# A change to a kernel

A Trainium2 kernel in raw Bass. Each change is traced through the code before it is run; then its result is given, and at the end why.

## The inputs

From the reference program:

~~~python
kernel_name = 'mk_vit_tower_cls_d4_tok_img768_r4_22caa5'
~~~

The reference program's inputs, by name, type and shape:

~~~text
x: float32 [64, 3, 84, 84]
cls_tok: float32 [1, 1, 192]
L0_tok_conv_w: float32 [192, 3, 16, 16]
L0_tok_conv_b: float32 [192]
L0_tok_pos_table: float32 [1024, 192]
L0_attn_qA: float32 [192, 48]
L0_attn_qB: float32 [48, 192]
L0_attn_kA: float32 [192, 48]
L0_attn_kB: float32 [48, 192]
L0_attn_vA: float32 [192, 48]
L0_attn_vB: float32 [48, 192]
L0_attn_o_w: float32 [192, 192]
L0_ffn_gate_w: float32 [192, 32]
L0_ffn_gate_b: float32 [32]
L0_ffn_w1: float32 [32, 192, 768]
L0_ffn_b1: float32 [32, 768]
L0_ffn_w2: float32 [32, 768, 192]
L0_ffn_b2: float32 [32, 192]
L1_attn_qkv_w: float32 [2304, 192]
L1_attn_proj_w: float32 [192, 768]
L1_attn_proj_b: float32 [192]
L1_attn_tab_kv: float32 [30, 64]
L1_attn_tab_kh: float32 [30, 64]
L1_attn_tab_vv: float32 [30, 64]
L1_attn_tab_vh: float32 [30, 64]
L1_ffn_Wg: float32 [192, 8]
L1_ffn_W1: float32 [8, 192, 768]
L1_ffn_b1: float32 [8, 768]
L1_ffn_W2: float32 [8, 768, 192]
L1_ffn_b2: float32 [8, 192]
L2_attn_qkv_w: float32 [576, 192]
L2_attn_proj_w: float32 [192, 192]
L2_attn_proj_b: float32 [192]
L2_attn_rand_matrix: float32 [12, 16, 32]
L2_ffn_ln1_g: float32 [192]
L2_ffn_ln1_b: float32 [192]
L2_ffn_in_w: float32 [576, 192]
L2_ffn_in_b: float32 [576]
L2_ffn_out_w: float32 [192, 192]
L2_ffn_out_b: float32 [192]
L2_ffn_mlp_w1: float32 [192, 768]
L2_ffn_mlp_b1: float32 [768]
L2_ffn_mlp_w2: float32 [768, 192]
L2_ffn_mlp_b2: float32 [192]
L2_ffn_ln2_g: float32 [192]
L2_ffn_ln2_b: float32 [192]
L2_ffn_gate_w: float32 [4, 192]
L2_ffn_gate_b: float32 [4]
L2_ffn_exp_w1: float32 [4, 192, 768]
L2_ffn_exp_b1: float32 [4, 768]
L2_ffn_exp_w2: float32 [4, 768, 192]
L2_ffn_exp_b2: float32 [4, 192]
L3_attn_Wq: float32 [192, 192]
L3_attn_bq: float32 [192]
L3_attn_Wk: float32 [192, 192]
L3_attn_bk: float32 [192]
L3_attn_Wv: float32 [192, 192]
L3_attn_bv: float32 [192]
L3_attn_Wo: float32 [192, 192]
L3_attn_bo: float32 [192]
L3_ffn_g1: float32 [192]
L3_ffn_b1: float32 [192]
L3_ffn_g2: float32 [192]
L3_ffn_b2: float32 [192]
L3_ffn_Wr: float32 [192]
L3_ffn_br: float32 []
L3_ffn_Wq: float32 [192, 192]
L3_ffn_bq: float32 [192]
L3_ffn_Wk: float32 [192, 192]
L3_ffn_bk: float32 [192]
L3_ffn_Wv: float32 [192, 192]
L3_ffn_bv: float32 [192]
L3_ffn_Wo: float32 [192, 192]
L3_ffn_bo: float32 [192]
L3_ffn_Wm: float32 [192, 192]
L3_ffn_bm: float32 [192]
L3_ffn_W1: float32 [192, 768]
L3_ffn_bf1: float32 [768]
L3_ffn_W2: float32 [768, 192]
L3_ffn_bf2: float32 [192]
~~~

## The kernel

This version passes the check below. Parts that the changes do not touch are left out, as marked.

~~~python
import numpy as np
import concourse.bass as bass
from concourse import mybir
from contextlib import ExitStack
F32 = mybir.dt.float32
F32R = mybir.dt.float32r
I32 = mybir.dt.int32
ALU = mybir.AluOpType
ACT = mybir.ActivationFunctionType
AX = mybir.AxisListType
D = 192
DA = 128
DB = D - DA
IMG, SLOT = 64, 26
SIDE = 5
TOK = IMG * SLOT
TILES = TOK // 128
HID = 768
HC = HID // 128
PIX = 768
# ... lines 21 to 26 stand in the diff
class Signal:
    def __init__(self, sem, at):
        self.sem, self.at = sem, at
class Attention:
    def __init__(self, dram, kind, H, d, G, qk, qcol, vcol, C, dve_steps, scale=1.0, bias=None, vb=None, ob=None,
                 no=2, R=96, NC=2, low_rank=False, mix=False):
        self.dram, self.kind, self.H, self.d, self.G = dram, kind, H, d, G
        self.qk, self.qcol, self.vcol, self.C, self.dve_steps = qk, qcol, vcol, C, dve_steps
        self.scale, self.bias, self.vb, self.ob, self.no = scale, bias, vb, ob, no
        self.no_q = 4 if kind == "performer" else NC
        self.R, self.NC, self.HCH, self.low_rank, self.mix = R, NC, H // NC, low_rank, mix
class Columns:
    def __init__(self, spec):
        self.at, self.n = {}, 0
        for name, width in spec:
            self.at[name] = (self.n, width)
            self.n += width
    def __getitem__(self, name):
        a, w = self.at[name]
        return slice(a, a + w)
    def lo(self, name):
# ... lines 48 to 54 stand in the diff
                     ("ln_L2f1", 4), ("ln_L2f2", 4), ("ln_L3f1", 4), ("ln_L3f2", 4),
                     ("L0_g", 64), ("L1_g", 16), ("L2_g", 8), ("L3_r", 4),
                     ("L0_b2", D), ("L1_b2", D), ("L2e_b2", D),
                     ("rand", 2 * D), ("tabk", 40), ("tabv", 64)])
ROW_COLS = Columns([("ones", 128), ("L0_gb", 32), ("L1_gb", 8), ("L2_gb", 4),
                    ("L3_br", 2), ("L2m_b2", D), ("L3_b2", D),
                    ("L3_bo", D), ("L3_bm", D)])
def vit_tower(nc, a, out, stop=99):
    ctx = ExitStack()
    def sb(name, shape, dt=F32, scope=None):
        return (scope or ctx).enter_context(nc.sbuf_tensor(name, shape, dt))
    def pb(name):
        return ctx.enter_context(nc.psum_tensor(name, [128, 512], F32))
    signals = {}
    def signal(name, start=START):
        signals[name] = Signal(ctx.enter_context(nc.semaphore(name)), start)
        return signals[name]
    with ctx:
        h_tok = sb("h_tok", [128, TILES, D])
        y_tok = sb("y_tok", [128, TILES, D])
        n_tok = sb("n_tok", [128, TILES, D])
# ... lines 76 to 80 left out
        shp = sb("shp", [128, SHAPE_COLS.n])
        dat = sb("dat", [128, DATA_COLS.n])
        row = sb("row", [1, ROW_COLS.n])
        gate = sb("gate", [128, TILES, 32])
        gate_t = feat[0:32, 1, :]
        gsc = feat[:, 0, :].rearrange("p (k n) -> p k n", k=4)
# ... lines 87 to 89 left out
        sml = sb("sml", [128, 160])
# ... lines 91 to 98 left out
        w2 = [sb(f"w2_{j}", [128, HC, 2 * D], F32R, ex) for j in range(2)]
# ... lines 100 to 118 left out
        at = ExitStack()
# ... lines 120 to 131 left out
        v_x = sb("v_x", [128, 2 * 1536 + 128], scope=at)
        z_t = [sb(f"z_t{j}", [128, 12, SLOT], scope=at) for j in range(2)]
        p_t = [sb(f"p_t{j}", [128, 12, 32], scope=at) for j in range(2)]
        p_x = [sb(f"p_x{j}", [128, 12, 32], scope=at) for j in range(2)]
        o_f = sb("o_f", [128, 2 * 6 * 208], scope=at)
        m12 = sb("m12", [128, 4, 12], scope=at)
        rel = [sb(f"rel{j}", [128, 12, 20], scope=at) for j in range(2)]
        bits = sb("bits", [128, 12, SLOT], scope=at)
# ... lines 140 to 145 stand in the diff
                 "w_in0", "w_in1", "w_split", "h_full", "h_act", "h_split", "y_full", "y_used", "att_in",
                 "job_full", "job_used", "staged", "bd_zero", "bd_full", "bd_low", "qk_ready", "s_full", "s_used", "z_full", "p_full",
# ... lines 148 to 153 stand in the diff
        def base(**adds):
            b = {k: signals[k].at for k in adds}
            for k, v in adds.items():
                signals[k].at += v
            return b
        def hold(eng):
            eng.sem_inc(s["holds"].sem, 1)
        def chain(eng, sig, n):
            def link(ins):
                ins.then_inc(sig.sem, 1)
                n[0] += 1
                eng.wait_ge(sig.sem, n[0])
            return link
# ... lines 167 to 175 left out
        def preload(func):
            c = 156 + (ACT.Sqrt, ACT.Exp).index(func) if func in (ACT.Sqrt, ACT.Exp) else 158
            nc.scalar.activation(sml[:, c:c + 1], shp[:, 0:1], func)
        def bc(ap, shape):
            return ap.to_broadcast(shape)
        def conv_phase():
            b = base(job_full=TILES, job_used=TILES)
            def tensor(pe):
# ... lines 184 to 188 left out
                def bias(t):
# ... lines 190 to 203 left out
            def vector(dve):
                dve.wait_ge(s["consts_in"].sem, 16 * CONSTS)
                for t in range(TILES):
                    dve.wait_ge(s["job_full"].sem, b["job_full"] + t + 1)
                    nc.vector.tensor_tensor(h_tok[:, t, :], bank[t % 8][:, 0:D], tok0[:, t, :],
                                            ALU.add).then_inc(s["job_used"].sem, 1)
            phases.append(dict(tensor=tensor, vector=vector))
        def norm_phase(src, dst, *others):
            b = base(dve_step=2 * TILES + 2, act_step=1, scale_full=1)
            ON_DVE = 7
            def vector(dve):
# ... lines 215 to 220 left out
                nc.vector.tensor_scalar(rstd[:, 0, :], mv[:, :, 1], LN_EPS, None,
                                        ALU.add).then_inc(s["dve_step"].sem, 1)
# ... lines 223 to 225 left out
                nc.vector.scalar_tensor_tensor(rstd[:, 3, :], mv[:, :, 0], -1.0, rstd[:, 2, :], ALU.mult,
                                               ALU.mult).then_inc(s["scale_full"].sem, 1)
# ... lines 228 to 230 left out
            def scalar(act):
                preload(ACT.Sqrt)
                act.wait_ge(s["dve_step"].sem, b["dve_step"] + 2 * TILES + 1)
                nc.scalar.activation(rstd[:, 1, :], rstd[:, 0, :], ACT.Sqrt).then_inc(s["act_step"].sem, 1)
                act.wait_ge(s["scale_full"].sem, b["scale_full"] + 1)
                for t in range(ON_DVE, TILES):
                    nc.scalar.activation(dst[:, t, :], src[:, t, :], ACT.Identity, bias=rstd[:, 3, t:t + 1],
                                         scale=rstd[:, 2, t:t + 1])
            phases.append(beside(dict(vector=vector, scalar=scalar), *others))
        def transpose_b(o, x):
            ident = shp[:, SHAPE_COLS["ident"]]
            nc.tensor.transpose(o, x[:, DB:D], ident)
            return nc.tensor.transpose(o[0:DB, :], x[:, DA:D], ident)
        TBLK = [(0, 2), (2, 4), (6, 4), (10, 3)]
        def features_phase(src, *others, ln=None, norm_of=None):
            b = base(t_full=4, t_used=4, dve_step=2 * TILES + 4, root=4, normed=4, hi_full=4, scale_full=4, lo_full=4, hi_step=8 if ln else 0)
            ident = shp[:, SHAPE_COLS["ident"]]
            def banks(i, n):
                return bank[2 * i][:, 0:128 * n], bank[2 * i + 1][:, 0:128 * n]
            def tensor(pe):
                for i, (t0, n) in enumerate(TBLK):
                    if norm_of is not None:
                        pe.wait_ge(s["normed"].sem, b["normed"] + i + 1)
                    pa, pbk = banks(i, n)
                    for j in range(n):
                        y = src[:, t0 + j, :]
                        nc.tensor.transpose(pa[:, 128 * j:128 * j + 128], y[:, 0:DA], ident)
                        ins = transpose_b(pbk[:, 128 * j:128 * j + 128], y)
                    ins.then_inc(s["t_full"].sem, 1)
            def scalar(act):
                def root(i):
                    t0, n = TBLK[i]
                    act.wait_ge(s["dve_step"].sem, b["dve_step"] + 2 * (t0 + n) + i + 1)
                    nc.scalar.activation(rstd[:, 1, t0:t0 + n], rstd[:, 0, t0:t0 + n], ACT.Sqrt)\
                        .then_inc(s["root"].sem, 1)
                def normalise(i):
                    t0, n = TBLK[i]
                    act.wait_ge(s["scale_full"].sem, b["scale_full"] + i + 1)
                    for t in range(t0, t0 + n):
                        ins = nc.scalar.activation(src[:, t, :], norm_of[:, t, :], ACT.Identity,
                                                   bias=rstd[:, 3, t:t + 1], scale=rstd[:, 2, t:t + 1])
                    ins.then_inc(s["normed"].sem, 1)
                def high(i):
                    t0, n = TBLK[i]
# ... lines 275 to 301 left out
            def vector(dve):
                def statistics(i):
                    t0, n = TBLK[i]
                    first = b["dve_step"] + 2 * t0 + i
                    for t in range(t0, t0 + n):
                        nc.vector.bn_stats(stats[:, t, :], norm_of[:, t, :]).then_inc(s["dve_step"].sem, 1)
                    for t in range(t0, t0 + n):
                        dve.wait_ge(s["dve_step"].sem, first + t - t0 + 1)
# ... lines 310 to 313 left out
                def scales(i):
                    t0, n = TBLK[i]
# ... lines 316 to 353 left out
        def gates(E, g_col, gb_col, kind):
            steps = {"softmax": 8, "top1": 12, "top2": 24}[kind]
# ... lines 356 to 375 left out
                        ins = nc.tensor.matmul(o, row[0:1, ROW_COLS["ones"]], row[0:1, ROW_COLS[gb_col]],
                                               start=False, stop=True)
                ins.then_inc(s["job_full"].sem, 1)
            def turn(pe):
                pe.wait_ge(s["job_full"].sem, b["job_full"] + 6)
                for t in range(TILES):
                    if t >= 3:
                        pe.wait_ge(s["t_used"].sem, b["t_used"] + t - 2)
                    nc.tensor.transpose(bank[1 + t % 3][0:E, 0:128], gate[:, t, 0:E],
                                        shp[:, SHAPE_COLS["ident"]]).then_inc(s["t_full"].sem, 1)
                pe.wait_ge(s["t_used"].sem, b["t_used"] + TILES)
# ... lines 387 to 402 left out
            def vector(dve):
# ... lines 404 to 420 left out
                if kind != "top2":
# ... lines 422 to 425 left out
                    inv = bc(sml[:, 32:32 + TILES].unsqueeze(2), n3)
# ... lines 427 to 455 left out
        def expert_weights(E, dram, after):
            b = base(w_split=4 * E, w_in0=16 * ((E + 1) // 2), w_in1=16 * (E // 2))
            def sync(sp):
                sp.wait_ge(s[after[0]].sem, after[1])
                for e in range(min(E, 2)):
                    sp.dma_start(raw[e][:, :], dram[e]).then_inc((s["w_in0"], s["w_in1"])[e].sem, 16)
            def gpsimd(pool):
                split_weights(pool, b, 0, 0, 0)
            return dict(sync=sync), dict(gpsimd=gpsimd), b
        def split_weights(pool, b, e, j, i, before_low=None):
# ... lines 466 to 471 left out
            nc.gpsimd.tensor_copy(w2[j][:, :, 0:D], r2).then_inc(s["w_split"].sem, 1)
# ... lines 473 to 475 left out
            nc.gpsimd.tensor_tensor(w1_lo[j][:, :, :], r1, w1_hi[j][:, :, :].bitcast(F32),
                                    ALU.subtract).then_inc(s["w_split"].sem, 1)
            pool.wait_ge(s["w_split"].sem, b["w_split"] + 4 * e + 2)
            nc.gpsimd.tensor_tensor(w2[j][:, :, D:2 * D], r2, w2[j][:, :, 0:D].bitcast(F32),
                                    ALU.subtract).then_inc(s["w_split"].sem, 1)
        def experts_phase(E, dram, b1_col, b2_col, res, func, weights, gating=None):
# ... lines 482 to 495 left out
            def sync(sp):
                if E > 2:
                    with sp.Fori(0, E // 2 - 1) as i:
                        for j in range(2):
                            sp.wait_ge(s["w_split"].sem, b["w_split"] + 4 * (2 * i + j + 1))
                            sp.dma_start(raw[j][:, :], dram[bass.ds(2 * i + j + 2, 1)]
                                         .rearrange("o p n -> p (o n)")).then_inc(w_in[j].sem, 16)
            def gpsimd(pool):
                def next_weights(e, j, i):
                    pool.wait_ge(s["h_split"].sem, b["h_split"] + 24 * e + 12)
                    def before_low():
                        pool.wait_ge(s["h_split"].sem, b["h_split"] + 24 * e + 24)
                        hold(pool)
                    split_weights(pool, b, e + 1, j, i, before_low)
                if E > 1:
                    next_weights(0, 1, 0)
                    with pool.Fori(0, E // 2 - 1) as i:
                        for j in range(2):
                            next_weights(2 * i + 1 + j, j, i + 1)
            def tensor(pe):
                if gating:
                    gating["tensor"][0](pe)
                def second_biases():
                    if gating:
                        gating["tensor"][1](pe)
                    for t in range(TILES):
# ... lines 522 to 527 left out
                        nc.tensor.matmul(bank[t % 4][:, 0:D], l, r, start=True, stop=True)\
                            .then_inc(s["y_full"].sem, 1)
                def up(e, j, k):
                    t0, nt = BLOCKS[k]
                    c = slice(128 * t0, 128 * (t0 + nt))
                    for m in range(HC):
                        n = 24 * e + 6 * k + m
                        pe.wait_ge(s["h_act"].sem, b["h_act"] + n - 3)
                        o = bank[4 + (6 * k + m) % 4][:, 0:128 * nt]
                        mc = slice(128 * m, 128 * m + 128)
                        five(o, [w1_hi[j][:, 0, mc], w1_hi[j][:, 1, mc]],
                             [w1_lo[j][:, 0, mc], w1_lo[j][:, 1, mc]],
                             xa_hi[:, c], xa_lo[:, c], xb[:, c], True).then_inc(s["h_full"].sem, 1)
                def down(e, j, k):
                    t0, nt = BLOCKS[k]
                    for t in range(nt):
# ... lines 544 to 546 left out
                        pe.wait_ge(s["y_used"].sem, b["y_used"] + n - (3 if t0 + t else 0))
# ... lines 548 to 554 left out
                        ins.then_inc(s["y_full"].sem, 1)
# ... lines 556 to 565 left out
            def scalar(act):
# ... lines 567 to 569 left out
                def body(e, j, i):
                    for k, (t0, nt) in enumerate(BLOCKS):
                        for m in range(HC):
# ... lines 573 to 575 left out
                            col = DATA_COLS.lo(b1_col) + m
                            hold(act)
                            bias = dat[:, col:col + 1] if E == 1 else dat[:, bass.ds(HC * e + col, 1)]
                            nc.scalar.activation(hid[(6 * k + m) % 3][:, 0:128 * nt],
                                                 bank[4 + (6 * k + m) % 4][:, 0:128 * nt], func,
                                                 bias=bias).then_inc(s["h_act"].sem, 1)
# ... lines 582 to 584 left out
            def vector(dve):
                if gating:
                    gating["vector"](dve)
                def add_second_biases():
                    for t in range(TILES):
                        dve.wait_ge(s["y_full"].sem, b["y_full"] + t + 1)
                        nc.vector.tensor_tensor(res[:, t, :], bank[t % 4][:, 0:D], res[:, t, :],
                                                ALU.add).then_inc(s["y_used"].sem, 1)
                def split(e, j, k):
                    t0, nt = BLOCKS[k]
# ... lines 595 to 597 left out
                    if not (is_first(e) and k == 0):
                        dve.wait_ge(s["y_full"].sem, b["y_full"] + prev)
                    for m in range(HC):
# ... lines 601 to 606 left out
                        nc.vector.tensor_tensor(hid_lo[k % 2][:, m, 0:w], h,
                                                hid_hi[k % 2][:, m, 0:w].bitcast(F32),
                                                ALU.subtract).then_inc(s["h_split"].sem, 1)
                def gather(e, j, k):
                    t0, nt = BLOCKS[k]
                    for t in range(t0, t0 + nt):
                        n = TILES * (e + 1) + t
                        dve.wait_ge(s["y_full"].sem, b["y_full"] + n + 1)
                        o = bank[t % 4]
                        g = 1.0 if E == 1 else gate[:, t, bass.ds(e, 1)]
                        nc.vector.scalar_tensor_tensor(res[:, t, :], o[:, 0:D], g, res[:, t, :], ALU.mult,
                                                       ALU.add).then_inc(s["dve_step"].sem, 1)
                        done_splits = 6 * min(k + 2, 4)
                        dve.wait_ge(s["dve_step"].sem, b["dve_step"] + STEPS * e + done_splits + t + 1)
                        nc.vector.scalar_tensor_tensor(res[:, t, :], o[:, D:2 * D], g, res[:, t, :], ALU.mult,
                                                       ALU.add).then_inc(s["y_used"].sem, 1)
                def body(e, j, i):
                    split(e, j, 0)
                    if is_first(e):
                        add_second_biases()
                    for k in range(1, 4):
                        split(e, j, k)
# ... lines 629 to 634 stand in the diff
            v = x[:, :, :].rearrange("p t d -> p (t d)")
            q = y_tok[:, :, :].rearrange("p t d -> p (t d)")
            top, one, sc, inv = (sml[:, 150 + j:151 + j] for j in range(4))
            def tensor(pe):
                pe.wait_ge(s["dve_step"].sem, b["dve_step"] + 1)
                nc.tensor.transpose(bank[0][0:1, 0:128], top, shp[:, SHAPE_COLS["ident"]])\
                    .then_inc(s["t_full"].sem, 1)
                pe.wait_ge(s["dve_step"].sem, b["dve_step"] + 4)
                nc.tensor.matmul(bank[1][:, 0:1], row[0:1, ROW_COLS["ones"]], one[0:1, :], start=True, stop=True)\
                    .then_inc(s["job_full"].sem, 1)
# ... lines 645 to 661 left out
        def route_phase():
            KEEP = max(1, int(round(0.15 * SLOT)))
            b = base(dve_step=9 + 4 * 2 + 4 * 4, job_full=4 + 12, job_used=4 + 12, bridge=112)
            turn_d = nc.dram_tensor("turn", (3, TOK), F32).ap()
# ... lines 666 to 674 left out
            def sync(sp):
                sp.wait_ge(s["phase_done"].sem, 3 * ROUTE[0])
                sp.dma_start(k_x[0:IMG, 1800:1800 + SLOT * SLOT], a["earlier"]).then_inc(s["bridge"].sem, 16)
                sp.wait_ge(s["job_used"].sem, b["job_used"] + 4)
                sp.dma_start(turn_d[0:1, :], s_row).then_inc(s["bridge"].sem, 16)
                sp.wait_ge(s["bridge"].sem, b["bridge"] + 32)
                sp.dma_start(s26, by_image(0)).then_inc(s["bridge"].sem, 16)
                sp.wait_ge(s["dve_step"].sem, b["dve_step"] + 9)
                sp.dma_start(by_image(1), w26).then_inc(s["bridge"].sem, 16)
                sp.dma_start(by_image(2), m26).then_inc(s["bridge"].sem, 16)
                sp.wait_ge(s["bridge"].sem, b["bridge"] + 80)
                sp.dma_start(w_row, turn_d[1:2, :]).then_inc(s["bridge"].sem, 16)
                sp.dma_start(m_row, turn_d[2:3, :]).then_inc(s["bridge"].sem, 16)
# ... lines 688 to 699 left out
                    nc.tensor.matmul(bank[4 + x % 4][:, 0:NJ], row[0:1, ROW_COLS["ones"]],
                                     src[:, NJ * j:NJ * (j + 1)], start=True, stop=True).then_inc(s["job_full"].sem, 1)
            def scalar(act):
                for j in range(4):
                    act.wait_ge(s["job_full"].sem, b["job_full"] + j + 1)
                    nc.scalar.activation(s_row[:, NJ * j:NJ * (j + 1)], bank[j][0:1, 0:NJ], ACT.Sigmoid,
                                         bias=row[0:1, ROW_COLS.lo("L3_br"):ROW_COLS.lo("L3_br") + 1])\
                        .then_inc(s["job_used"].sem, 1)
            def vector(dve):
# ... lines 709 to 731 left out
                for x in range(12):
# ... lines 733 to 737 left out
                    if r == 0:
                        nc.vector.tensor_tensor(o_f[:, 0:NJ], feat[:, 0, c], p, ALU.mult)
                        link(nc.vector.tensor_tensor(o_f[:, NJ:2 * NJ], feat[:, 1, c], p, ALU.mult))
                        nc.vector.tensor_reduce(pool[:, :, mc], o_f[:, 0:2 * NJ].rearrange(
                            "p (c m t) -> p c m t", c=2, t=SLOT), AX.X, ALU.add).then_inc(s["job_used"].sem, 1)
# ... lines 743 to 763 left out
                for _ in range(8):
                    dve.sem_inc(s["dve_step"].sem, 1)
# ... lines 766 to 772 left out
            def vector(dve):
                nc.vector.tensor_tensor(dst[:, :, :], dst[:, :, :], src[:, :, :], ALU.add)
            phases.append(dict(vector=vector))
        def attention_weights(cfg, after):
# ... lines 777 to 783 left out
            def sync(sp):
                sp.wait_ge(s["phase_done"].sem, 3 * after)
                if low_rank:
                    sp.dma_start(low[:, :], a[cfg.dram + "_low"]).then_inc(s["att_in"].sem, 16)
                    sp.dma_start(wp_raw[:, 2 * cfg.C:cols], a[cfg.dram]).then_inc(s["att_in"].sem, 16)
                else:
                    sp.dma_start(wp_raw[:, 0:cols], a[cfg.dram]).then_inc(s["att_in"].sem, 16)
# ... lines 791 to 804 left out
            def scalar(act):
                for m in range(5 if low_rank else 0):
                    for k in range(2):
                        n = 2 * m + k
                        act.wait_ge(s["job_full"].sem, b["job_full"] + n + 1)
                        c = k * cfg.C + D * m
                        nc.scalar.activation(wp_raw[:, c:c + D], bank[n % 4][:, 0:D], ACT.Identity)\
                            .then_inc(s["job_used"].sem, 1)
                act.wait_ge(s["att_in"].sem, b["att_in"] + (32 if low_rank else 16))
                if low_rank:
                    act.wait_ge(s["job_used"].sem, b["job_used"] + 10)
                nc.scalar.activation(wp_hi[:, 0:cols], wp_raw[:, 0:cols], ACT.Identity)\
                    .then_inc(s["att_hi"].sem, 1)
            def gpsimd(pool):
                for m in pads[:-2] + pads[-1:]:
                    nc.gpsimd.memset(m.bitcast(F32) if m.dtype == F32R else m, 0.0)
                pool.wait_ge(s["att_hi"].sem, b["att_hi"] + 1)
                nc.gpsimd.tensor_tensor(wp_lo[:, 0:cols], wp_raw[:, 0:cols], wp_hi[:, 0:cols].bitcast(F32),
                                        ALU.subtract).then_inc(s["pool_step"].sem, 1)
                pool.wait_ge(s["pool_step"].sem, b["pool_step"] + 1)
                nc.gpsimd.memset(pads[-2], 0.0).then_inc(s["att_ready"].sem, 1)
            return dict(sync=sync, tensor=tensor, scalar=scalar, gpsimd=gpsimd)
        def attention(cfg, res, *others):
# ... lines 828 to 934 left out
                        pool.wait_ge(s["av_full"].sem, b["av_full"] + halves * (t - 1))
# ... lines 936 to 948 left out
            def tensor(pe):
# ... lines 950 to 1015 left out
                        ins.then_inc(s["av_full"].sem, 1)
# ... lines 1017 to 1065 left out
                def add_back(i, g):
                    used("out", i, 1)
                    ident = shp[:, SHAPE_COLS["ident"]]
# ... lines 1069 to 1093 left out
            def scalar(act):
# ... lines 1095 to 1099 left out
                def projections(i, ys):
                    if cfg.kind != "performer":
                        act.wait_ge(s["k_done"].sem, b["k_done"] + i)
                    for y in ys:
# ... lines 1104 to 1112 left out
                        if cfg.bias:
                            col = DATA_COLS.lo(cfg.bias + {"q": "_qb", "k": "_kb"}[kind]) + c
# ... lines 1115 to 1136 left out
                            act.wait_ge(s["av_full"].sem, b["av_full"] + halves * (t - 1))
# ... lines 1138 to 1152 left out
                        act.wait_ge(s["av_full"].sem, b["av_full"] + halves * (t - 1))
# ... lines 1154 to 1170 left out
                def values(i, g):
# ... lines 1172 to 1176 left out
                    for v in range(halves):
                        act.wait_ge(s["av_full"].sem, b["av_full"] + halves * t + v + 1)
                        src = bank[av_banks[(halves * t + v) % NA]][:, 0:104 * m].rearrange("p (c n) -> p c n", c=m)
                        dst = o4[:, v * m:v * m + m, g, :]
                        if cfg.vb:
                            for c in range(no):
                                col = DATA_COLS.lo(cfg.vb) + c
                                ins = nc.scalar.activation(dst[:, c], src[:, c], ACT.Identity,
                                                           bias=dat[:, col:col + 1])
# ... lines 1186 to 1188 left out
                def project_out(i):
                    for k in range(2):
                        o = job("out", i, k)[:, 0:n]
                        dst = feat[:, k, n * i:n * i + n]
                        if cfg.ob:
                            col = DATA_COLS.lo(cfg.ob) + k
# ... lines 1195 to 1218 left out
            def vector(dve):
# ... lines 1220 to 1224 left out
                def link(ins):
                    tick(ins)
                    dve.wait_ge(s["it_dve"].sem, done[0])
                def spread(i):
# ... lines 1229 to 1239 left out
                    for c in range(NC):
                        last = ("fk", i, c) if cfg.kind == "performer" else ("qk", i, qk.index(("k", c)))
# ... lines 1242 to 1252 left out
                def shift(t, g):
# ... lines 1254 to 1263 left out
                    if cfg.kind == "log2":
                        link(nc.vector.tensor_reduce(mx, sc, AX.X, ALU.max))
                        link(nc.vector.tensor_scalar(mx, mx, LOG2E, None, ALU.mult))
                        nc.vector.scalar_tensor_tensor(z, sc, LOG2E, bc(mx.unsqueeze(2), n3), ALU.mult,
                                                       ALU.subtract).then_inc(s["s_used"].sem, 1)
# ... lines 1269 to 1277 left out
                    if cfg.kind == "causal":
                        mask = shp[:, SHAPE_COLS["causal"]].unsqueeze(1).to_broadcast(n3)
                        nc.vector.tensor_tensor(z, sc, mask, ALU.add).then_inc(s["s_used"].sem, 1)
                        dve.wait_ge(s["s_used"].sem, b["s_used"] + t + 1)
                        src = z
                    if cfg.kind == "rel":
# ... lines 1284 to 1305 left out
                        nc.vector.tensor_tensor(z4, s4, rel_u[:, 0, :, :].unsqueeze(3).to_broadcast(g4),
                                                ALU.add).then_inc(s["s_used"].sem, 1)
# ... lines 1308 to 1375 left out
                def add_back(i, g):
                    for y in added_back(i, g):
                        dve.wait_ge(s["t_full"].sem, b["t_full"] + y + 1)
                        nc.vector.tensor_tensor(res[:, y, :], bank[back_banks[y % NB]][:, 0:D], res[:, y, :],
                                                ALU.add).then_inc(s["t_used"].sem, 1)
# ... lines 1381 to 1401 left out
                    lambda x: 96 * x, 4 * D, 5 * D, 25, scale=32 ** -0.5, low_rank=True)
        l1 = Attention("L1_att", "rel", 12, 64, 2, [(k, c) for k in ("q", "k") for c in range(6)],
                    lambda x: 128 * x, 12 * 128, 18 * 128, 65, scale=0.125, ob="L1_ob", no=6, R=128, NC=6)
        l2a = Attention("L2_att", "performer", dve_steps=17, ob="L2a_ob", NC=4, **std)
        l2f = Attention("L2_fat", "softmax", dve_steps=17, scale=0.25, bias="L2f", vb="L2f_vb", ob="L2f_ob", **std)
        l3a = Attention("L3_att", "log2", dve_steps=25, bias="L3a", vb="L3a_vb", ob="L3a_ob", **std)
        l3f = Attention("L3_fat", "softmax", dve_steps=19, scale=0.25, bias="L3f", vb="L3f_vb", ob="L3f_ob", mix=True,
# ... lines 1409 to 1414 stand in the diff
        attention(l0, h_tok, load)
        features_phase(n_tok, split, norm_of=h_tok)
# ... lines 1417 to 1427 stand in the diff
        features_phase(n_tok, ln="ln_L2f1", norm_of=y_tok)
        load, split, w = expert_weights(1, a["L2_mlp"], scores_done())
        attention(l2f, y_tok, load)
        features_phase(y_tok, split)
        experts_phase(1, a["L2_mlp"], "L2m_b1", "L2m_b2", y_tok, ACT.Gelu, w)
        load, split, w = expert_weights(4, a["L2_exp"], ("phase_done", 3 * len(phases)))
        features_phase(n_tok, load, split, ln="ln_L2f2", norm_of=y_tok)
# ... lines 1435 to 1442 left out
        features_phase(n_tok, ln="ln_L3f1", norm_of=y_tok)
# ... lines 1444 to 1446 left out
        load, split, w = expert_weights(1, a["L3_mlp"], scores_done())
        attention(l3f, y_tok, load)
        features_phase(n_tok, split, ln="ln_L3f2", norm_of=y_tok)
# ... lines 1450 to 1457 left out
        def run(eng, kind):
            for n, ph in enumerate(phases):
                if kind in ph:
                    ph[kind](eng)
                if kind != "gpsimd":
                    eng.drain().then_inc(s["phase_done"].sem, 1)
                eng.wait_ge(s["phase_done"].sem, 3 * (n + 1))
        @block.sync
        def _(sp):
            for dst, src in ((conv_w[:, :, :], a["conv_w"]), (conv_row[:, :], a["conv_row"])):
                sp.dma_start(dst, src).then_inc(s["conv_in"].sem, 16)
            for c in range(PIX // 128):
# ... lines 1470 to 1475 stand in the diff
            sp.wait_ge(s["phase_done"].sem, 3 * len(phases))
            sp.dma_start(out, h_tok[:, :, :]).then_inc(s["out_done"].sem, 16)
            sp.wait_ge(s["out_done"].sem, 16)
        @block.gpsimd
        def _(pool):
            for n in started:
                pool.sem_inc(signals[n].sem, START)
# ... lines 1483 to 1498 left out
def shape_pack():
# ... lines 1500 to 1505 left out
    inv = 1.0 / 10000.0 ** (np.arange(0, 32, 2, dtype=np.float32) / 32)
# ... lines 1507 to 1526 left out
def expert_pack(w1, w2):
    E = w1.shape[0]
    o = np.zeros((E, 128, RAW), w1.dtype)
    v = o[:, :, :2 * HID].reshape(E, 128, 2, HID)
    v[:, :, 0] = w1[:, :DA]
    v[:, :DB, 1] = w1[:, DA:]
    v[:, DB:, 1] = w1[:, DA:]
# ... lines 1534 to 1539 stand in the diff
    g = {k: np.asarray(v) for k, v in i.items()}
    f = np.float32
    dat = np.zeros((128, DATA_COLS.n), f)
    row = np.zeros((1, ROW_COLS.n), f)
# ... lines 1544 to 1550 stand in the diff
    for name, v in (("L2f_qb", g["L2_ffn_in_b"][:D]), ("L2f_kb", g["L2_ffn_in_b"][D:2 * D]),
                    ("L3a_qb", g["L3_attn_bq"]), ("L3a_kb", g["L3_attn_bk"]),
                    ("L3f_qb", g["L3_ffn_bq"]), ("L3f_kb", g["L3_ffn_bk"])):
        col(name, v.reshape(2, 96).T)
    for name, v in (("L2f_vb", g["L2_ffn_in_b"][2 * D:]), ("L3a_vb", g["L3_attn_bv"]), ("L3f_vb", g["L3_ffn_bv"])):
        col(name, pad2(v[:, None])[:, :, 0])
    for name, v in (("L1_ob", g["L1_attn_proj_b"]), ("L2a_ob", g["L2_attn_proj_b"]), ("L2f_ob", g["L2_ffn_out_b"]),
                    ("L3a_ob", g["L3_attn_bo"]), ("L3f_ob", g["L3_ffn_bm"])):
# ... lines 1559 to 1599 left out
    pos = g["L0_tok_pos_table"][(bins[:, None] * 32 + bins).reshape(-1)]
    tok0 = np.zeros((IMG, SLOT, D), f)
    tok0[:, 0] = g["cls_tok"][0, 0]
    tok0[:, 1:] = pos
    arrays = {
        "conv_row": np.concatenate([(np.arange(TOK) % SLOT != 0).astype(f), g["L0_tok_conv_b"]])[None],
        "shape_pack": shape_pack(), "data_pack": dat, "row_pack": row,
        "pixels": px.reshape(PIX // 128, 128, TOK).transpose(1, 0, 2),
# ... lines 1608 to 1614 stand in the diff
    }
    def att(name, qkv, o):
        o = pad2(o).reshape(128, -1) if o.shape[0] == D else \
            o.reshape(-1, 128, D).transpose(1, 0, 2).reshape(128, -1)
        arrays[name] = np.concatenate([pad2(qkv).reshape(128, -1), o], 1) if qkv is not None else o
    def twice(m):
        m = m.T
        return [m[:, :DA], m[:, DA:], m[:, DA:]]
# ... lines 1623 to 1635 left out
    arrays["earlier"] = np.tile((t[None, :] < t[:, None]).astype(f).reshape(1, -1), (IMG, 1))
# ... lines 1637 to 1650 left out
~~~

## The check

Each version is built for the chip and then run in the instruction-level simulator with its race detector on. The run must end, and the outputs must be finite and agree with the reference within bounds. A version can fail by a data race, a semaphore race, a deadlock, NaN or inf, wrong values, a read of memory that it has not written, or a refusal by the build. The simulator fills memory that was never written with NaN and refuses most reads of bytes that still belong to an earlier tile.

## Change 1, to the kernel above

~~~diff
--- before.py
+++ after.py
@@ -21,6 +21,10 @@
 BLOCKS = [(0, 3), (3, 3), (6, 3), (9, 4)]
 RAW = 2 * HID + HC * D
 START = 64
+ROW = 200
+PLACES = (TOK + 8 * 127) // 128
+PACK = RAW + 8
+ROUTE_COLS_8 = 128 + 128 + 13 * 8 + 64 + PLACES * 8
 LN_EPS = 1e-5
 LOG2E = 1.4426950408889634
 BIG = 1.0e30
@@ -48,7 +52,7 @@
         return self.at[name][0]
 SHAPE_COLS = Columns([("ident", 128), ("head16", 6), ("head32", 3), ("head64", 2), ("cos", SLOT), ("sin", SLOT),
                       ("causal", SLOT), ("halfnorm", D), ("rowcol", 10), ("outside", 1), ("order8", 8)])
-DATA_COLS = Columns([("L0_b1", 32 * HC), ("L1_b1", 8 * HC), ("L2m_b1", HC), ("L2e_b1", 4 * HC), ("L3_b1", HC),
+DATA_COLS = Columns([("L0_b1", 32 * HC), ("L2m_b1", HC), ("L2e_b1", 4 * HC), ("L3_b1", HC),
                      ("L2f_qb", 2), ("L2f_kb", 2), ("L3a_qb", 2), ("L3a_kb", 2), ("L3f_qb", 2), ("L3f_kb", 2),
                      ("L2f_vb", 2), ("L3a_vb", 2), ("L3f_vb", 2),
                      ("L1_ob", 2), ("L2a_ob", 2), ("L2f_ob", 2), ("L3a_ob", 2), ("L3f_ob", 2),
@@ -140,6 +144,23 @@
         rel_u = sb("rel_u", [128, 2, 12, 5], scope=at)
         rel_a = sb("rel_a", [128, 12, 32], scope=at)
         at.close()
+        dp = ExitStack()
+        x_ext = sb("x_ext", [128, TILES, ROW], scope=dp)
+        rp = sb("rp", [128, ROUTE_COLS_8], scope=dp)
+        w_e = [sb(f"w_e{j}", [128, PACK], scope=dp) for j in range(3)]
+        x_in = [sb(f"x_in{j}", [128, ROW], scope=dp) for j in range(4)]
+        x_t = [sb(f"x_t{j}", [128, 256], scope=dp) for j in range(2)]
+        h_e = [sb(f"h_e{j}", [128, HC, 128], scope=dp) for j in range(2)]
+        y_e = [sb(f"y_e{j}", [128, D], scope=dp) for j in range(4)]
+        cum = [sb(f"cum{j}", [128, TILES, 8], scope=dp) for j in range(2)]
+        tot = sb("tot", [128, 8], scope=dp)
+        nbl = sb("nbl", [128, 3, 8], scope=dp)
+        wide = sb("wide", [128, 8 * PLACES], scope=dp)
+        slot_f = sb("slot_f", [128, TILES], scope=dp)
+        slot = sb("slot", [128, TILES], I32, dp)
+        place_f = sb("place_f", [1, PLACES], scope=dp)
+        place = sb("place", [1, PLACES], I32, dp)
+        dp.close()
         bank = [pb(f"bank{j}") for j in range(8)]
         pix_in = [ctx.enter_context(nc.semaphore(f"pix_in{c}")) for c in range(PIX // 128)]
         names = ["consts_in", "conv_in", "phase_done", "dve_step", "act_step", "pool_step",
@@ -148,6 +169,13 @@
                  "px_full", "av_full", "av_used", "t_full", "t_used", "out_done", "bridge", "k_done",
                  "o_split", "it_dve", "holds", "root", "normed", "hi_full", "scale_full", "lo_full", "hi_step", "rel_table", "att_hi", "att_ready"]
         s = {n: signal(n) for n in names}
+        route = {n: ctx.enter_context(nc.semaphore("route_" + n)) for n in
+                 ("rows_clear", "tables", "counted", "ranked", "slots", "places", "rows_out", "x_turned", "x_kept", "up_full",
+                  "hid_full", "y_full", "y_kept", "b_full", "b_used", "step")}
+        w_e_in = [ctx.enter_context(nc.semaphore(f"w_e_in{j}")) for j in range(3)]
+        x_e_in = [ctx.enter_context(nc.semaphore(f"x_e_in{j}")) for j in range(4)]
+        y_out = [ctx.enter_context(nc.semaphore(f"y_out{j}")) for j in range(4)]
+        y_tok_in = [ctx.enter_context(nc.semaphore(f"y_tok_in{j}")) for j in range(4)]
         s["consts_in"].at = s["w_in0"].at = s["w_in1"].at = s["att_in"].at = s["out_done"].at = s["bridge"].at = 0
         s["phase_done"].at = s["conv_in"].at = 0
         phases = []
@@ -629,6 +657,175 @@
                         gather(e, j, k - 1)
                     gather(e, j, 3)
                 over_experts(dve, body)
+            phases.append(dict(tensor=tensor, scalar=scalar, vector=vector, gpsimd=gpsimd, sync=sync))
+        def route_tables():
+            def sync(sp):
+                sp.dma_start(rp[:, :], a["route_tables"]).then_inc(route["tables"], 16)
+                sp.dma_start(x_ext[:, :, D:ROW], a["numbers"]).then_inc(route["tables"], 16)
+            return dict(sync=sync)
+        def routed_phase(pack, b2_col, res, gating):
+            E, N = 8, PLACES
+            tri, ones, = rp[:, 0:128], rp[:, 128:256]
+            upto = rp[:, 256:360].rearrange("p (e k) -> p e k", e=E)
+            before = rp[:, 360:424].rearrange("p (e f) -> p e f", e=E)
+            places = rp[0:1, 424:424 + E * N].rearrange("p (b e) -> p b e", e=E)
+            chosen = gsc[:, 2, 0:TILES * E]
+            c3 = chosen.rearrange("p (t e) -> p t e", e=E)
+            inv = sml[:, 32:32 + TILES]
+            rows_d, back_d = route_rows, route_back
+            def sync(sp):
+                sp.wait_ge(route["places"], 1)
+                for p in range(N):
+                    if p >= 3:
+                        sp.wait_ge(route["y_full"], p - 2)
+                    e = sp.value_load(place[0:1, p:p + 1], min_val=0, max_val=E - 1)
+                    sp.dma_start(w_e[p % 3][:, :], pack[bass.ds(e, 1)].rearrange("o p n -> p (o n)"))\
+                        .then_inc(w_e_in[p % 3], 16)
+                    if p == 0:
+                        sp.wait_ge(route["rows_out"], 16 * TILES)
+                    if p >= 4:
+                        sp.wait_ge(y_out[p % 4], 16 * (p // 4))
+                    sp.dma_start(x_in[p % 4][:, :], rows_d[128 * p:128 * p + 128, :]).then_inc(x_e_in[p % 4], 16)
+                for j in range(4):
+                    sp.wait_ge(y_out[j], 16 * (N // 4))
+                for q, (t0, nt) in enumerate(BLOCKS):
+                    sp.dma_start(y_tok[:, t0:t0 + nt, :], back_d[128 * t0:128 * (t0 + nt), :]
+                                 .rearrange("(t p) d -> p t d", p=128)).then_inc(y_tok_in[q], 16)
+            def gpsimd(pool):
+                pool.wait_ge(route["rows_clear"], 16)
+                pool.wait_ge(route["tables"], 32)
+                pool.wait_ge(route["slots"], 1)
+                for t in range(TILES):
+                    nc.gpsimd.indirect_dma_start(rows_d[:, :], bass.IndirectOffsetOnAxis(slot[:, t:t + 1], 0),
+                                                 x_ext[:, t, :], None).then_inc(route["rows_out"], 16)
+                for p in range(N):
+                    pool.wait_ge(route["y_kept"], p + 1)
+                    pool.wait_ge(x_e_in[p % 4], 16 * (p // 4 + 1))
+                    nc.gpsimd.indirect_dma_start(
+                        back_d[:, :], bass.IndirectOffsetOnAxis(x_in[p % 4][:, D:D + 1].bitcast(I32), 0),
+                        y_e[p % 4][:, :], None).then_inc(y_out[p % 4], 16)
+            def tensor(pe):
+                gating["tensor"][0](pe)
+                pe.wait_ge(route["tables"], 32)
+                pe.wait_ge(route["counted"], 1)
+                o = bank[0][:, 0:TILES * E]
+                last = cum[0]
+                nc.tensor.matmul(bank[0][:, TILES * E:TILES * E + E], ones, last[:, TILES - 1, :], start=True, stop=True)
+                nc.tensor.matmul(o, tri, chosen, start=True, stop=False)
+                nc.tensor.matmul(o[:, E:], ones, last[:, 0:TILES - 1, :].rearrange("p t e -> p (t e)"),
+                                 start=False, stop=True).then_inc(route["ranked"], 1)
+                gating["tensor"][1](pe)
+                for t in range(TILES):
+                    if t >= 4:
+                        pe.wait_ge(route["b_used"], t - 3)
+                    nc.tensor.matmul(bank[4 + t % 4][:, 0:D], gate_t[0:E, 128 * t:128 * t + 128],
+                                     dat[0:E, DATA_COLS[b2_col]], start=True, stop=True).then_inc(route["b_full"], 1)
+                pe.wait_ge(route["b_used"], TILES)
+                def turn(p):
+                    pe.wait_ge(x_e_in[p % 4], 16 * (p // 4 + 1))
+                    if p >= 2:
+                        pe.wait_ge(route["x_kept"], p - 1)
+                    ident = shp[:, SHAPE_COLS["ident"]]
+                    nc.tensor.transpose(bank[6 + p % 2][:, 0:128], x_in[p % 4][:, 0:DA], ident)
+                    nc.tensor.transpose(bank[6 + p % 2][0:DB, 128:256], x_in[p % 4][:, DA:D], ident)\
+                        .then_inc(route["x_turned"], 1)
+                def up(p):
+                    pe.wait_ge(w_e_in[p % 3], 16 * (p // 3 + 1))
+                    pe.wait_ge(route["x_kept"], p + 1)
+                    w = w_e[p % 3]
+                    for m in range(HC):
+                        n = HC * p + m
+                        if n >= 4:
+                            pe.wait_ge(route["hid_full"], n - 3)
+                        o = bank[n % 4][:, 0:128]
+                        nc.tensor.matmul(o, w[:, 128 * m:128 * m + 128], x_t[p % 2][:, 0:128], start=True, stop=False)
+                        nc.tensor.matmul(o, w[0:DB, HID + 128 * m:HID + 128 * m + 128], x_t[p % 2][0:DB, 128:256],
+                                         start=False, stop=True).then_inc(route["up_full"], 1)
+                def down(p):
+                    if p >= 2:
+                        pe.wait_ge(route["y_kept"], p - 1)
+                    for m in range(HC):
+                        pe.wait_ge(route["hid_full"], HC * p + m + 1)
+                        ins = nc.tensor.matmul(bank[4 + p % 2][:, 0:D], h_e[p % 2][:, m, :],
+                                               w_e[p % 3][:, 2 * HID + D * m:2 * HID + D * m + D],
+                                               start=m == 0, stop=m == HC - 1)
+                    ins.then_inc(route["y_full"], 1)
+                turn(0)
+                up(0)
+                for p in range(1, N):
+                    turn(p)
+                    up(p)
+                    down(p - 1)
+                down(N - 1)
+            def scalar(act):
+                gating["scalar"][0](act)
+                gating["scalar"][1](act)
+                preload(ACT.Silu)
+                for p in range(N):
+                    for m in range(HC):
+                        act.wait_ge(route["up_full"], HC * p + m + 1)
+                        if p >= 2:
+                            act.wait_ge(route["y_full"], p - 1)
+                        o = bank[(HC * p + m) % 4][:, 0:128]
+                        nc.scalar.activation(h_e[p % 2][:, m, :], o, ACT.Silu, bias=w_e[p % 3][:, RAW + m:RAW + m + 1])\
+                            .then_inc(route["hid_full"], 1)
+            def vector(dve):
+                gating["vector"](dve)
+                link = chain(dve, Signal(route["step"], 0), [0])
+                steps = ((c3, cum[1], 1), (cum[1], cum[0], 2), (cum[0], cum[1], 4), (cum[1], cum[0], 8))
+                for f, o, w in steps:
+                    nc.vector.tensor_copy(o[:, 0:w, :], f[:, 0:w, :])
+                    link(nc.vector.tensor_tensor(o[:, w:TILES, :], f[:, w:TILES, :], f[:, 0:TILES - w, :], ALU.add))
+                dve.sem_inc(route["counted"], 1)
+                dve.wait_ge(route["tables"], 32)
+                dve.wait_ge(route["ranked"], 1)
+                n8 = [128, E, TILES]
+                w8 = wide[:, 0:E * TILES].rearrange("p (e k) -> p e k", e=E)
+                link(nc.vector.tensor_copy(tot[:, :], bank[0][:, TILES * E:TILES * E + E]))
+                link(nc.vector.tensor_tensor(w8, bc(tot[:, :].unsqueeze(2), n8), upto, ALU.is_gt))
+                link(nc.vector.tensor_reduce(nbl[:, 0, :], w8, AX.X, ALU.add))
+                w9 = wide[:, 0:E * E].rearrange("p (e f) -> p e f", e=E)
+                link(nc.vector.tensor_tensor(w9, nbl[:, 0, :].unsqueeze(1).to_broadcast([128, E, E]), before, ALU.mult))
+                link(nc.vector.tensor_reduce(nbl[:, 1, :], w9, AX.X, ALU.add))
+                w10 = wide[0:1, 0:E * N].rearrange("p (b e) -> p b e", e=E)
+                link(nc.vector.tensor_tensor(w10, nbl[0:1, 1, :].unsqueeze(1).to_broadcast([1, N, E]), places, ALU.is_le))
+                link(nc.vector.tensor_reduce(place_f[:, :], w10, AX.X, ALU.add))
+                link(nc.vector.tensor_scalar(place_f[:, :], place_f[:, :], float(E - 1), None, ALU.min))
+                nc.vector.tensor_copy(place[:, :], place_f[:, :]).then_inc(route["places"], 1)
+                link(nc.vector.tensor_tensor(nbl[:, 2, :], nbl[:, 1, :], nbl[:, 0, :], ALU.subtract))
+                w11 = wide[:, 0:TILES * E].rearrange("p (t e) -> p t e", e=E)
+                link(nc.vector.scalar_tensor_tensor(
+                    w11, nbl[:, 2, :].unsqueeze(1).to_broadcast([128, TILES, E]), 128.0,
+                    bank[0][:, 0:TILES * E].rearrange("p (t e) -> p t e", e=E), ALU.mult, ALU.add))
+                link(nc.vector.tensor_tensor(w11, w11, c3, ALU.mult))
+                link(nc.vector.tensor_reduce(slot_f[:, :], w11, AX.X, ALU.add))
+                nc.vector.tensor_copy(slot[:, :], slot_f[:, :]).then_inc(route["slots"], 1)
+                for t in range(TILES):
+                    dve.wait_ge(route["b_full"], t + 1)
+                    nc.vector.tensor_tensor(res[:, t, :], bank[4 + t % 4][:, 0:D], res[:, t, :], ALU.add)\
+                        .then_inc(route["b_used"], 1)
+                def keep_x(p):
+                    dve.wait_ge(route["x_turned"], p + 1)
+                    if p >= 2:
+                        dve.wait_ge(route["up_full"], HC * (p - 1))
+                    nc.vector.tensor_copy(x_t[p % 2][:, 0:128], bank[6 + p % 2][:, 0:128])
+                    nc.vector.tensor_copy(x_t[p % 2][0:DB, 128:256], bank[6 + p % 2][0:DB, 128:256])\
+                        .then_inc(route["x_kept"], 1)
+                def keep_y(p):
+                    dve.wait_ge(route["y_full"], p + 1)
+                    if p >= 4:
+                        dve.wait_ge(y_out[p % 4], 16 * (p // 4))
+                    nc.vector.tensor_copy(y_e[p % 4][:, :], bank[4 + p % 2][:, 0:D]).then_inc(route["y_kept"], 1)
+                keep_x(0)
+                for p in range(1, N):
+                    keep_x(p)
+                    keep_y(p - 1)
+                keep_y(N - 1)
+                for q, (t0, nt) in enumerate(BLOCKS):
+                    dve.wait_ge(y_tok_in[q], 16)
+                    for t in range(t0, t0 + nt):
+                        nc.vector.scalar_tensor_tensor(res[:, t, :], y_tok[:, t, :], inv[:, t:t + 1], res[:, t, :],
+                                                       ALU.mult, ALU.add)
             phases.append(dict(tensor=tensor, scalar=scalar, vector=vector, gpsimd=gpsimd, sync=sync))
         def quantise_phase(x):
             b = base(dve_step=10, t_full=1, job_full=1)
@@ -1409,6 +1606,8 @@
                      **std)
         def scores_done():
             return "s_full", signals["s_full"].at + 16
+        route_rows = nc.dram_tensor("route_rows", (128 * PLACES, ROW), F32).ap()
+        route_back = nc.dram_tensor("route_back", (TOK + 128 * PLACES, D), F32).ap()
         conv_phase()
         features_phase(n_tok, attention_weights(l0, 1), norm_of=h_tok)
         load, split, w = expert_weights(32, a["L0_exp"], scores_done())
@@ -1417,11 +1616,10 @@
         g = gates(32, "L0_g", "L0_gb", "softmax")
         experts_phase(32, a["L0_exp"], "L0_b1", "L0_b2", h_tok, ACT.Gelu, w, g)
         features_phase(n_tok, attention_weights(l1, len(phases)), norm_of=h_tok)
-        load, split, w = expert_weights(8, a["L1_exp"], ("av_full", signals["av_full"].at + 2 * 14))
-        attention(l1, h_tok, load)
-        features_phase(n_tok, split, norm_of=h_tok)
+        attention(l1, h_tok)
+        features_phase(x_ext[:, :, 0:D], dict(sync=lambda sp, n=len(phases): sp.wait_ge(s["phase_done"].sem, 3 * n)), route_tables(), norm_of=h_tok)
         g = gates(8, "L1_g", None, "top1")
-        experts_phase(8, a["L1_exp"], "L1_b1", "L1_b2", h_tok, ACT.Silu, w, g)
+        routed_phase(a["L1_exp"], "L1_b2", h_tok, g)
         features_phase(n_tok, attention_weights(l2a, len(phases)), norm_of=h_tok)
         attention(l2a, h_tok)
         norm_phase(h_tok, y_tok, attention_weights(l2f, len(phases)))
@@ -1470,6 +1668,7 @@
                 sp.dma_start(pix[:, c, :], a["pixels"][:, c, :]).then_inc(pix_in[c], 16)
             for dst, src in loads:
                 sp.dma_start(dst, src).then_inc(s["consts_in"].sem, 16)
+            sp.dma_start(route_rows, a["rows_clear"]).then_inc(route["rows_clear"], 16)
             for ph in phases:
                 if "sync" in ph:
                     ph["sync"](sp)
@@ -1534,6 +1733,30 @@
     o[:, :, :2 * HID] = v.reshape(E, 128, 2 * HID)
     o[:, :, 2 * HID:] = w2.reshape(E, HC, 128, D).transpose(0, 2, 1, 3).reshape(E, 128, HC * D)
     return o
+def routed_pack(w1, w2, b1):
+    E = w1.shape[0]
+    o = np.zeros((E, 128, PACK), w1.dtype)
+    o[:, :, :RAW] = expert_pack(w1, w2)
+    o[:, :, RAW:RAW + HC] = b1.reshape(E, HC, 128).transpose(0, 2, 1)
+    return o
+def route_tables_pack():
+    o = np.zeros((128, ROUTE_COLS_8), np.float32)
+    p = np.arange(128)
+    o[:, 0:128] = p[:, None] < p[None, :]
+    o[:, 128:256] = 1
+    o[:, 256:360] = np.tile(128.0 * np.arange(13), 8)[None]
+    e = np.arange(8)
+    o[:, 360:424] = (e[None, :] <= e[:, None]).reshape(1, -1)
+    o[:, 424:] = np.repeat(np.arange(PLACES), 8)[None]
+    return o
+def numbers_pack():
+    o = np.zeros((128, TILES, ROW - D), np.int32)
+    o[:, :, 0] = 128 * np.arange(TILES)[None] + np.arange(128)[:, None]
+    return o.view(np.float32)
+def clear_pack():
+    o = np.zeros((128 * PLACES, ROW), np.float32)
+    o[:, D] = (TOK + np.arange(128 * PLACES)).astype(np.int32).view(np.float32)
+    return o
 def chunked_bias(b):
     return b.reshape(-1, HC, 128).transpose(2, 0, 1).reshape(128, -1)
 def layout(i):
@@ -1544,7 +1767,6 @@
     def col(name, v):
         dat[:v.shape[0], DATA_COLS[name]] = v
     col("L0_b1", chunked_bias(g["L0_ffn_b1"]))
-    col("L1_b1", chunked_bias(g["L1_ffn_b1"]))
     col("L2m_b1", chunked_bias(g["L2_ffn_mlp_b1"]))
     col("L2e_b1", chunked_bias(g["L2_ffn_exp_b1"]))
     col("L3_b1", chunked_bias(g["L3_ffn_bf1"]))
@@ -1608,7 +1830,8 @@
         "conv_w": g["L0_tok_conv_w"].reshape(D, PIX).T.reshape(PIX // 128, 128, D).transpose(1, 0, 2),
         "tok0": tok0.reshape(TILES, 128, D).transpose(1, 0, 2),
         "L0_exp": expert_pack(g["L0_ffn_w1"], g["L0_ffn_w2"]),
-        "L1_exp": expert_pack(g["L1_ffn_W1"], g["L1_ffn_W2"]),
+        "L1_exp": routed_pack(g["L1_ffn_W1"], g["L1_ffn_W2"], g["L1_ffn_b1"]),
+        "route_tables": route_tables_pack(), "numbers": numbers_pack(), "rows_clear": clear_pack(),
         "L2_mlp": expert_pack(g["L2_ffn_mlp_w1"][None], g["L2_ffn_mlp_w2"][None]),
         "L2_exp": expert_pack(g["L2_ffn_exp_w1"], g["L2_ffn_exp_w2"]),
         "L3_mlp": expert_pack(g["L3_ffn_W1"][None], g["L3_ffn_W2"][None]),
~~~

### Trace

1. Hunks in order.
- Constants: PLACES = (1664+1016)//128 = 20, ROW = 200, PACK = 2688+8 = 2696, ROUTE_COLS_8 = 128+128+104+64+160 = 584.
- `L1_b1` leaves DATA_COLS.
- A new scope `dp` reuses the bytes of `at`: x_ext, rp, w_e x3, x_in x4, x_t, h_e, y_e x4, cum, nbl, wide, slot, place.
- 31 semaphores are added, starting at 0.
- `route_tables` and `routed_phase` are added, using banks 0 to 7.
- DRAM gains route_rows [2560,200] and route_back [4224,192].
- The L1 weight prefetch is removed; features go to x_ext; experts_phase becomes routed_phase.
- Sync issues the rows_clear DMA; host packs are added.

2. Space and aliasing. In bytes: x_ext 10400, rp 2336, w_e 32352, x_in 3200, x_t 2048, h_e 6144, y_e 3072, the rest about 2 KB, roughly 61 KB. `at` has been closed, so these lie on attention buffers. Could table DMAs land while attention l1 runs? The extra sync `sp.wait_ge(s["phase_done"].sem, 3 * n)` with n = len(phases) after attention waits for all three engines' drains. x_ext columns 0:192 are written by ACT and 192:200 by DMA, disjoint. Later, attention_weights(l2a) waits on `3 * after`. The helper `beside`, which must chain two `sync` entries, is left out.

3. Removed waits. `load` and `split` went with their w_in and w_split counts. Those counts come from `base`, called for them only in expert_weights, whose L1 call is removed, so later phases keep matching. Nothing L1-related reads `n_tok` afterwards in the printed lines. `L1_b1` has no remaining printed reader.

4. Ranking. The steps are c3→cum1 (1), cum1→cum0 (2), cum0→cum1 (4), cum1→cum0 (8), so the inclusive sum over 13 tiles ends in cum[0], which PE names `last`. Each tensor_tensor is linked; the copy before it touches disjoint columns and VectorE's queue is strict FIFO. `counted` is incremented after the last link's wait.

5. Bank 0. The total goes to columns 104:112 with start=True. The next matmul's start=True clears bits over the bank, but not the data, as the Trainium skill's PSUM page states, and nothing accumulates onto 104:112 before DVE reads it. `tri` sets bits for 0:104, then the `ones` matmul adds to 8:104. Rank = exclusive in-tile + earlier tiles. Correct. DVE reads after `ranked`; PE meanwhile goes to banks 1-3 and 4-7. Bank 0 is next written by up(0), after `b_used` 13, which DVE issues after both bank 0 reads.

6. Could `gating["vector"]` wait on the turns that PE only issues after `counted`? `turn` waits on t_used, whose incrementer is in omitted lines. routed_phase calls two scalar parts, `gating["scalar"][0]` and `[1]`, one for each tensor part, consistent with ScalarE emptying the turns. No cycle can be shown from printed lines.

7. Block arithmetic. `upto` holds 128k, so count(tot > 128k) = ceil(tot/128), up to 13. `before` at (e,f) is f<=e, giving inclusive ends. Place b's expert is count(end_e <= b), clamped to 7. The sum of ceilings is at most 2680//128 = 20. Slot = 128*(end-blocks)+rank, below 2560. `wide` needs 104, 64, 160 and 104 columns and has 160; each reuse follows a link. All integers are exact in fp32.

8. Scatter. Pool waits for rows_clear 16, tables 32 and slots 1. There are 13 scatters with unique rows, 16 each; sync waits for 208, the full total. Are they racing in route_rows? Their rows are disjoint, provided `chosen` is one-hot; the lines writing it are omitted. Unfilled rows keep zeros and index TOK+r, so the way back also has unique targets, at most 4223. Ids are int bits stored as subnormal floats, moved only by DMA and read through bitcast(I32), so nothing flushes them.

9. Sync loop. p=0: w_e[0] loads, then rows_out, then x_in[0]. p=3: y_full>=1, so down(0) is done, and with it up(0) and ACT's bias reads of w_e[0]. p=4: y_out[0]>=16, scatter 0 done, hence y_kept 1 and turn(0) done; x_in[0] is free. p=19: y_full>=17, y_out[3]>=64. End: each y_out reaches 80 = 16*5. Every consecutive pair of DMAs on one semaphore is separated by a wait for the previous full count.

10. Progress for p=1: PE turn(1), up(1), down(0). up(1) at n=6 needs hid_full 3; ACT supplies it. p=2: ACT for 2 needs y_full 1, from down(0), already issued; keep_x(2) needs up_full 6, from up(0). down(2) needs y_kept 1, done in DVE's trip 1. p=10: turn(10) needs x_in[2], whose load needs y_full 8 and the scatter of 6, both behind PE's current point. p=19: up(19), down(18), down(19); keep_y(19) ends. No cycle.

11. PSUM. up uses banks n%4 and waits hid_full n-3, so the reader of n-4 is finished. down uses 4+p%2, waiting y_kept p-1. turn uses 6+p%2, waiting x_kept p-1. Bias matmuls use 4+t%4 with b_used t-3. Before turn(0), PE waits for b_used 13. No pair shares a bank at once.

12. Operands. x_t rows 0:64, columns 128:256, are written by the second copy before x_kept; w rows 0:64 at HID hold w1[DA:]. h_e is [hidden, token], giving [token, D]. The bias column RAW+m matches b1's packing. preload(Silu) selects column 158. Pool touches only SBUF and DRAM. place is int32 with bounds 0..7. Twenty `value_load` calls use registers; how they are recycled is not visible.

13. Return. Tokens 0..1663 are each written once, then the reload maps row 128t+p to y_tok[p,t]. DVE waits y_tok_in[q]. Is res read before its bias add completed? DVE's add → b_used 13 → PE → x_turned → DVE closes that. `inv` multiplies the unscaled expert output, while gate_t scales b2; for top-1 the weight is 1/sum, assuming sml 32:45 holds it as the `inv` line in gates suggests.

14. Weighing. No certain fault appears. The riskiest access is the dynamic-row scatter into route_rows and its reload, closed by `sp.wait_ge(route["rows_out"], 16 * TILES)`. Residual risk lies in omitted gate lines, `beside`, and how disjoint scatters are judged. A pass is the forecast.

Verdict before the run: it passes the check (chance of passing: 72 in 100).

### Result

The version passed the check. It also gave the right result on a Trainium2 chip.

## Why change 1 passed

A near version failed with a data race:

~~~text
PsumBankConflict: PSUM bank conflict (core 0): Activation READ(bank0) and the earlier PE WRITE(bank0) both use PSUM bank 0, partitions 0-31, and nothing orders them: the earlier instruction is PE instruction #11820 and engine Activation is only synchronized with PE instructions through #11815.
Prior Instruction I-18211 :  PE Matmult out=[dt.float32@bank0_set+384:[[512, 128], [1, 128]]] in=[dt.float32@x_t0_set:[[256, 128], [1, 128]], dt.float32@w_e0_set+384:[[2696, 128], [1, 128]]] start_tensor_calc=True stop_tensor_calc=False tile_size=(128, 128) tile_position=(0, 0) 
[cut]
~~~

From that version to this one (the hunks that bear on the fault; 4 others are left out):

~~~diff
--- before.py
+++ after.py
@@ -733,7 +735,8 @@
                     w = w_e[p % 3]
                     for m in range(HC):
-                        if p >= 2:
-                            pe.wait_ge(route["hid_full"], HC * (p - 2) + m + 1)
-                        o = bank[2 * (p % 2) + m // 4][:, 128 * (m % 4):128 * (m % 4) + 128]
+                        n = HC * p + m
+                        if n >= 4:
+                            pe.wait_ge(route["hid_full"], n - 3)
+                        o = bank[n % 4][:, 0:128]
                         nc.tensor.matmul(o, w[:, 128 * m:128 * m + 128], x_t[p % 2][:, 0:128], start=True, stop=False)
                         nc.tensor.matmul(o, w[0:DB, HID + 128 * m:HID + 128 * m + 128], x_t[p % 2][0:DB, 128:256],
@@ -764,5 +767,5 @@
                         if p >= 2:
                             act.wait_ge(route["y_full"], p - 1)
-                        o = bank[2 * (p % 2) + m // 4][:, 128 * (m % 4):128 * (m % 4) + 128]
+                        o = bank[(HC * p + m) % 4][:, 0:128]
                         nc.scalar.activation(h_e[p % 2][:, m, :], o, ACT.Silu, bias=w_e[p % 3][:, RAW + m:RAW + m + 1])\
                             .then_inc(route["hid_full"], 1)
~~~

The place that could most easily have broken is the PSUM hand-over between `up` on TensorE and the Silu on ScalarE. ScalarE's wait, `act.wait_ge(route["up_full"], HC * p + m + 1)`, covers only the chunk it is about to read, while PE runs ahead. `o = bank[n % 4][:, 0:128]` puts chunk n and the next three in four different banks, and `pe.wait_ge(route["hid_full"], n - 3)` delays chunk n until the reader of chunk n-4 has finished.

The near version packed chunks m = 0..3 of a place into one bank through `bank[2 * (p % 2) + m // 4]`, with no `hid_full` wait for p below 2. Its message shows a PE write at `bank0_set+384` with weights `w_e0_set+384`, so m = 3, against a ScalarE read of bank0 synchronized only through #11815. Two matmuls per chunk, counted back from #11820 if the numbering is consecutive, put #11815 at the end of m = 0. The read is therefore likely chunk 0's, in other columns of the same bank.

The deciding rule is in both the message and the Trainium skill's PSUM page: two engines may not touch one bank and 32-partition quadrant at once, even at disjoint columns. The chip run of this version was right; the near version on a chip is not run.

The trace in hindsight. The forecast was right. Step 11 decided it: `n % 4` with the `hid_full` wait of n-3. Step 14 ranked the row scatter as riskier than this bank rotation.

One step is false. Step 9 says "Every consecutive pair of DMAs on one semaphore is separated by a wait for the previous full count". The 13 scatters on `rows_out` and the 2 loads on `tables` have no wait between them. They are safe because their readers wait for the totals, 208 and 32.

Steps 2, 6 and 13 rested on left-out lines (`beside`, the gate code, the contents of `sml`), as did step 8's one-hot `chosen` and step 12's registers. The pass settles these for the tested inputs.

To carry over. When a loop lets TensorE write PSUM ahead of a ScalarE reader whose wait covers only its own chunk, map each chunk in flight to its bank: chunks at disjoint columns of one bank and 32-partition quadrant still conflict, so the wait must free that bank and quadrant before its next write.
